# A change to a kernel

A Trainium2 kernel in raw Bass for eight cores. Each change is traced through the code before it is run; then its result is given, and at the end why.

## The inputs

From the reference program:

~~~python
kernel_name = 'mk_flamingo_gated_d4_seqx_r8_6dfb48'
~~~

The reference program's inputs, by name, type and shape, before any split over the cores:

~~~text
x: float32 [4, 512, 128]
ctx_1024: float32 [4, 77, 128]
mask_Bx1xSxS2_if1: int32 [4, 1, 512, 77]
mask_BxS2_bk0: bool [4, 77]
g_xattn: float32 [4]
g_ffn: float32 [4]
L0_xattn_qkv_w: float32 [384, 128]
L0_xattn_qkv_b: float32 [384]
L0_xattn_sa_out_w: float32 [128, 128]
L0_xattn_sa_out_b: float32 [128]
L0_xattn_in_proj_w: float32 [384, 128]
L0_xattn_in_proj_b: float32 [384]
L0_xattn_mha_out_w: float32 [128, 128]
L0_xattn_mha_out_b: float32 [128]
L0_xattn_lin1_w: float32 [512, 128]
L0_xattn_lin1_b: float32 [512]
L0_xattn_lin2_w: float32 [128, 512]
L0_xattn_lin2_b: float32 [128]
L0_xattn_ln1_g: float32 [128]
L0_xattn_ln1_b: float32 [128]
L0_xattn_ln2_g: float32 [128]
L0_xattn_ln2_b: float32 [128]
L0_xattn_ln3_g: float32 [128]
L0_xattn_ln3_b: float32 [128]
L0_ffn_gate_w: float32 [16, 128]
L0_ffn_gate_b: float32 [16]
L0_ffn_We1: float32 [16, 128, 64]
L0_ffn_be1: float32 [16, 64]
L0_ffn_We2: float32 [16, 64, 128]
L0_ffn_be2: float32 [16, 128]
L0_ffn_We3: float32 [16, 128, 64]
L0_ffn_be3: float32 [16, 64]
L0_ffn_ws1: float32 [128, 128]
L0_ffn_bs1: float32 [128]
L0_ffn_ws2: float32 [128, 128]
L0_ffn_bs2: float32 [128]
L0_ffn_ws3: float32 [128, 128]
L0_ffn_bs3: float32 [128]
L1_xattn_Wv: float32 [8, 8]
L1_xattn_Wk: float32 [8, 8]
L1_xattn_Wq: float32 [8, 8]
L1_xattn_Wo: float32 [128, 128]
L1_xattn_bo: float32 [128]
L1_ffn_gate_w: float32 [8, 128]
L1_ffn_gate_b: float32 [8]
L1_ffn_W1: float32 [8, 128, 512]
L1_ffn_b1: float32 [8, 512]
L1_ffn_W2: float32 [8, 512, 128]
L1_ffn_b2: float32 [8, 128]
L2_xattn_ln_x_w: float32 [128]
L2_xattn_ln_x_b: float32 [128]
L2_xattn_ln_l_w: float32 [128]
L2_xattn_ln_l_b: float32 [128]
L2_xattn_Wq: float32 [128, 512]
L2_xattn_Wkv: float32 [128, 1024]
L2_xattn_q_scale: float32 [64]
L2_xattn_k_scale: float32 [64]
L2_xattn_Wo: float32 [512, 128]
L2_xattn_ln_o_w: float32 [128]
L2_xattn_ln_o_b: float32 [128]
L2_ffn_gate_w: float32 [8, 128]
L2_ffn_expert_bias: float32 [8]
L2_ffn_w1: float32 [8, 128, 352]
L2_ffn_w2: float32 [8, 352, 128]
L2_ffn_w3: float32 [8, 128, 352]
L3_xattn_Wq1: float32 [128, 128]
L3_xattn_Wk1: float32 [128, 128]
L3_xattn_Wv1: float32 [128, 128]
L3_xattn_Wq2: float32 [128, 128]
L3_xattn_Wk2: float32 [128, 128]
L3_xattn_Wv2: float32 [128, 128]
L3_xattn_fc1_w: float32 [128, 128]
L3_xattn_fc1_b: float32 [128]
L3_xattn_fc2_w: float32 [128, 128]
L3_xattn_fc2_b: float32 [128]
L3_xattn_ln1_g: float32 [128]
L3_xattn_ln1_b: float32 [128]
L3_xattn_ln2_g: float32 [128]
L3_xattn_ln2_b: float32 [128]
L3_xattn_ln3_g: float32 [128]
L3_xattn_ln3_b: float32 [128]
L3_ffn_W_fc: float32 [512, 128]
L3_ffn_b_fc: float32 [512]
L3_ffn_A_fc: float32 [16, 128]
L3_ffn_B_fc: float32 [512, 16]
L3_ffn_W_proj: float32 [128, 512]
L3_ffn_b_proj: float32 [128]
L3_ffn_A_proj: float32 [16, 512]
L3_ffn_B_proj: float32 [128, 16]
~~~

## The kernel

This version passes the check below. Parts that the changes do not touch are left out, as marked.

~~~python
from contextlib import ExitStack
import concourse.bass as bass
from concourse import mybir
F32 = mybir.dt.float32
I32 = mybir.dt.int32
U8 = mybir.dt.uint8
U16 = mybir.dt.uint16
BF16 = mybir.dt.bfloat16
ALU = mybir.AluOpType
ACT = mybir.ActivationFunctionType
AX = mybir.AxisListType
P = 128
B, T, S2 = 4, 512, 77
NT = T // P
HALF = T // 2
CORES = 8
J = 2
OWN, OTHER = 0, 1
PAIR, ALONE = (OWN, OTHER), (OWN,)
# ... lines 20 to 26 stand in the diff
          + [f"l2_q{c}" for c in range(4)] + [f"l2_k{c}" for c in range(4)] + [f"l2_v{c}" for c in range(4)]
          + [f"l2_o{c}" for c in range(4)]
# ... lines 29 to 39 left out
PAIR_NORMS = ["l0_in", "l0_1", "l0_2", "l0_3", "l0_moe", "l1_in", "l1_moe"]
OWN_NORMS = ["l2_lat", "l2_out", "l2_moe", "l3_in", "l3_1"]
# ... lines 42 to 49 left out
class Order:
    def __init__(self, *pair, own=()):
        self.pair, self.own = list(pair), list(own)
    def __call__(self, name, j=J - 1):
# ... lines 54 to 59 stand in the diff
    def tag(self, ins):
        ins.then_inc(self.s, 1)
        self.n += 1
    def settle(self):
        if self.n:
            self.eng.wait_ge(self.s, self.n)
    def link(self, ins):
        self.tag(ins)
        self.settle()
def flamingo_kernel(nc, x, ctx_t, ctx_k, attn_mask, key_mask, earlier, half, gates, blocks, cols, rows, consts, picks, own_values,
                    gate16, be2, l1_gate, l2_gate, We1, We2, We3, W1, W2, w1, w2, w3, A_fc, B_fc, A_proj, B_proj, out):
    with ExitStack() as ctx:
# ... lines 72 to 76 left out
        def sem(name):
            if name not in semaphores:
                semaphores[name] = ctx.enter_context(nc.semaphore(name))
            return semaphores[name]
        psum = ctx.enter_context(nc.psum_tensor("psum", [P, 8, 512], F32))
        def bank(j, k):
            return psum[:, 4 * j + k, :]
# ... lines 84 to 91 left out
        be2_sb = sb("be2_sb", [3 * 16, P])
        we1_sb = sb("we1_sb", [P, 16, 64])
        we3_sb = sb("we3_sb", [P, 16, 64])
        we2_sb = sb("we2_sb", [P, 8, P])
# ... lines 96 to 106 left out
        gated_bias = sb("gated_bias", [P, 2])
        lora_sb = sb("lora_sb", [16, 2, 512 + P])
        def blk(name):
            return blocks_sb[:, BLOCKS.index(name), :]
        def col(name):
            i = COLS.index(name)
            return cols_sb[:, i:i + 1]
# ... lines 114 to 121 left out
        def pair_pick(p):
            return picks_sb[0:48, P + 8 + p * P:P + 8 + (p + 1) * P].bitcast(BF16)
        XT = [sb(f"XT{j}", [P, T]) for j in range(J)]
        FA = [sb(f"FA{j}", [P, T]) for j in range(J)]
        FB = [sb(f"FB{j}", [P, T]) for j in range(J)]
        FC = [sb(f"FC{j}", [P, T]) for j in range(J)]
# ... lines 128 to 135 left out
        used = [0]
        def take(n, rows_=P):
            a = arena[0:rows_, used[0]:used[0] + n]
            used[0] += n
            assert used[0] <= 15104, used[0]
            return a
# ... lines 142 to 147 left out
        loaded_l0_moe = sem("loaded_l0_moe")
# ... lines 149 to 159 left out
        ROUNDS = [(0, 1), (B - 1, B - 2)]
# ... lines 161 to 181 left out
            nc.vector.tensor_copy(blk("l1_q"), psum[:, 1, 0:P]).then_inc(folded, 1)
# ... lines 183 to 195 left out
        def stages_of(r):
            LAST = r == len(ROUNDS) - 1
            def rsem(name):
                return sem(f"{name}_{r}")
# ... lines 200 to 227 left out
            def pe_keep_warm(dst, n):
                for _ in range(n):
                    nc.tensor.matmul(dst, picks_sb[:, 0:P].bitcast(BF16), picks_sb[:, 0:T].bitcast(BF16),
                                     start=True, stop=True)
# ... lines 232 to 261 left out
            def dve_norm_scale(dve, name, j):
                dve.wait_ge(norm_rstd, norm(name, j))
                for t in range(norm_tiles(name)):
                    nc.vector.tensor_scalar(XN[j][:, t, :], norm_bank(name, j, 3)[:, t * P:(t + 1) * P],
                                            mv[j][:, t, 0:1], rstd[j][:, t:t + 1],
                                            ALU.subtract, ALU.mult).then_inc(norm_xn, 1)
            def dve_norm(dve, ch, name):
                for j in lanes_of(name):
                    dve_norm_stats(dve, ch, name, j)
                for j in lanes_of(name):
                    dve_norm_scale(dve, name, j)
            def pool_norm(pool, name, lanes=None):
                n = norm_tiles(name)
                for j in lanes or lanes_of(name):
                    pool.wait_ge(norm_var, norm(name, j))
                    nc.gpsimd.tensor_tensor(rstd[j][:, 0:n], var[j][:, 0:n], minus_half[:, 0:n], ALU.pow)\
                        .then_inc(norm_rstd, 1)
            def act_norm(act, name, buf, g=None, b=None, lanes=None):
                for j in lanes or lanes_of(name):
                    act.wait_ge(norm_out, norm(name, j))
                    dst = buf[j][:, :] if name in PAIR_NORMS else buf[OWN][:, tokens(j)]
# ... lines 283 to 295 left out
            att_scores = rsem("att_scores")
            att_centred = rsem("att_centred")
            att_exps = rsem("att_exps")
            att_inv = rsem("att_inv")
            att_normed = rsem("att_normed")
# ... lines 301 to 306 stand in the diff
            FLAT = HU * S2
            CHUNKS = -(-FLAT // P)
            GROUP = 32
            UNITS_OF = {"l0": 2, "l1": 4}
            HEAD_DIM = {"l0": 16, "l1": 8}
            att_units = {"l0": [(j, t, 0) for j in range(J) for t in range(NT)],
                         "l1": [(j, 2 * tp + s, h) for j in range(J) for tp in range(NT // 2) for h in range(2)
                                for s in range(2)]}
            att_base = {"l0": 0, "l1": len(att_units["l0"])}
            used[0] = 0
            RING = 4
            weights = [take(CHUNKS * P) for _ in range(RING)]
            weights_t = [take(CHUNKS * 2 * P).rearrange("p (c q) -> p c q", q=2 * P) for _ in range(4)]
            k_feat = [take(S2) for _ in range(J)]
            row_max = [take(HU) for _ in range(RING)]
            row_sum = [take(HU) for _ in range(RING)]
            row_inv = [take(HU) for _ in range(RING)]
            ATT_END = used[0]
# ... lines 325 to 332 stand in the diff
                return psum[:, 4 * j:4 * j + 2, :].rearrange("p b n -> p (b n)")[:, 4 * P - P:4 * P + 4 * P]
            def pe_keys_values(j, keys, values):
                nc.tensor.matmul(bank(j, 0)[:, 0:S2], keys, ctxT[j][:, :], start=True, stop=True)
                for c in range(CHUNKS):
                    last = nc.tensor.matmul(flat_values(j)[:, c * P:(c + 1) * P], ctx_flat[j][:, c * P:(c + 1) * P],
                                            values, start=True, stop=True)
                return last
            def dve_own_values(j, layer):
                own = own_values_sb[:, ("l0", "l1").index(layer), :].bitcast(BF16)
                return nc.vector.tensor_tensor(v_flat[j].rearrange("p c f -> p (c f)"), flat_values(j), own, ALU.mult)
            def group_parts(layer, group):
                wide = GROUP // HEAD_DIM[layer] * S2
                half, g = (0, group) if layer == "l0" else divmod(group, 2)
                return half, range(g * wide // P, ((g + 1) * wide - 1) // P + 1)
            def score_banks(u):
# ... lines 348 to 358 stand in the diff
                    u = base + n
                    if layer == "l0" and n == len(units) // J:
                        pe.wait_ge(l0_act, l0_a("q", 1))
                    if n >= 2:
                        pe.wait_ge(att_centred, u - 1)
                    for q in range(2):
                        h = half * HU + 4 * q
                        dst = psum[:, 2 * (u % 2) + q, 0:4 * S2]
                        if layer == "l1":
                            nc.tensor.matmul(dst, picks_sb[:, 0:P].bitcast(BF16),
                                             blocked[j][:, t * S2:(t + 1) * S2].unsqueeze(1).to_broadcast([P, 4, S2]),
                                             start=True, stop=False)
# ... lines 371 to 399 stand in the diff
                for n in range(len(units)):
# ... lines 401 to 411 stand in the diff
                    u = base + n
                    act.wait_ge(att_centred, u + 1)
                    w = weights[u % RING][:, 0:FLAT]
# ... lines 415 to 420 left out
                for n in range(len(units)):
# ... lines 422 to 435 stand in the diff
                    u = base + n
                    w, m = weights[u % RING][:, 0:FLAT], row_max[u % RING]
                    s = score_banks(u)
                    dve.wait_ge(att_scores, u + 1)
                    if n >= RING:
                        dve.wait_ge(att_turned, u - RING + 1)
                    ch.link(nc.vector.tensor_reduce(m.rearrange("p (b h) -> p b h", b=2), s, AX.X, ALU.max))
# ... lines 443 to 448 stand in the diff
                    u = base + n
                    if n + 2 < len(units):
                        centre(n + 2)
# ... lines 452 to 466 stand in the diff
                        .then_inc(att_normed, 1)
                    if u - att_base[layer] in meanwhile:
                        meanwhile[u - att_base[layer]]()
            def att_halves(layer):
                return att_base[layer] + len(att_units[layer])
# ... lines 472 to 478 stand in the diff
            l0_d = Order("r1", "kv", "r2", "r3")
            used[0] = 0
            hidden = [take(4 * T) for _ in range(J)]
            def l0_attn_pe(pe):
# ... lines 483 to 507 left out
                pe.wait_ge(l0_act, l0_a("q", 0))
                pe.wait_ge(l0_dve, l0_d("kv", 0))
                att_pe(pe, "l0", FB, lambda: pe.wait_ge(l0_dve, l0_d("kv", 1)))
                for j in range(J):
                    pe.wait_ge(l0_act, l0_a("ca", j))
                    nc.tensor.matmul(bank(j, 2), blk("l0_mo"), FC[j][:, :], start=True, stop=True).then_inc(l0_prod, 1)
                for j in range(J):
                    pe.wait_ge(l0_dve, l0_d("r2", j))
# ... lines 516 to 537 stand in the diff
                    act.wait_ge(l0_prod, l0_p("kv", j))
                    nc.scalar.activation(k_feat[j], bank(j, 0)[:, 0:S2], ACT.Identity, bias=col("l0_bk"))\
                        .then_inc(l0_act, 1)
                act_norm(act, "l0_1", FA, "ln1_g", "ln1_b")
                for j in range(J):
                    act.wait_ge(l0_prod, l0_p("q", j))
                    nc.scalar.activation(FB[j][:, :], bank(j, 3), ACT.Identity, bias=col("l0_bq")).then_inc(l0_act, 1)
# ... lines 545 to 549 left out
                for j in range(J):
                    act.wait_ge(l0_prod, l0_p("up", j))
                    for c in range(4):
                        last = nc.scalar.activation(hidden[j][:, c * T:(c + 1) * T], bank(j, c), ACT.Relu,
                                                    bias=col(f"l0_bup{c}"))
                    last.then_inc(l0_act, 1)
                act_norm(act, "l0_3", FA, "ln3_g", "ln3_b")
            def l0_attn_dve(dve, ch):
# ... lines 558 to 583 left out
                for j in range(J):
                    dve.wait_ge(l0_prod, l0_p("mo", j))
# ... lines 586 to 600 stand in the diff
                for j in range(J):
                    nc.gpsimd.memset(ctx_flat[j][:, FLAT:], 0.0)
                    nc.gpsimd.tensor_copy(by_head(ctx_flat[j][:, 0:FLAT]),
                                          ctxT[j][:, :].unsqueeze(1).to_broadcast([P, HU, S2])).then_inc(ctx_flat_made, 1)
# ... lines 605 to 608 left out
            route_e = rsem("route_e")
            route_x = rsem("route_x")
            route = Order("l0", own=("l1", "l2"))
# ... lines 612 to 626 left out
            def route_exp(act, name, n, js=PAIR):
                act.wait_ge(route_e, route(name, js[-1]))
                l = every(js, both_logit)[:, :, 0:n]
                nc.scalar.activation(l, l, ACT.Exp).then_inc(route_x, len(js))
# ... lines 631 to 672 left out
            def turned(dst, n):
                return dst.bitcast(BF16)[0:3 * n, 0:T]
            def pe_turn_combine(pe, dst, j, n):
                for t in range(NT):
                    i = (j * NT + t) * 3 * n
                    last = nc.tensor.transpose(turned(dst, n)[:, t * P:(t + 1) * P], both_parts[:, i:i + 3 * n],
# ... lines 679 to 783 stand in the diff
                sc, s16 = both_score[:, :, :], both_score[:, :, :].rearrange("p t (g i) -> p (t g) i", i=4)
# ... lines 785 to 798 left out
                ch.link(nc.vector.tensor_scalar(group_a, group_a, 1.0, -LOW, ALU.subtract, ALU.mult))
# ... lines 800 to 829 stand in the diff
            l1_a = Order("k", "ca")
            l1_dve = rsem("l1_dve")
            l1_keys = rsem("l1_keys")
            def l1_head_keys(eng, j):
                return eng.tensor_tensor(k_heads[j].rearrange("p (h s) -> p h s", s=S2),
                                         k_feat[j].unsqueeze(1).to_broadcast([P, 16, S2]),
                                         const("heads8").unsqueeze(2).to_broadcast([P, 16, S2]), ALU.mult)
            def l1_out_bank(j):
                return psum[:, 4, :] if LAST and j == OTHER else bank(j, 2) if not LAST else psum[:, 6, :]
            def l1_out_pe(pe, j):
                pe.wait_ge(l1_act, l1_a("ca", j))
                nc.tensor.matmul(l1_out_bank(j), blk("l1_o"), FC[j][:, :], start=True, stop=True).then_inc(l1_prod, 1)
            def l1_heads_act(act, j):
                act.wait_ge(att_pv, att_base["l1"] + len(att_units["l1"]) // J * (j + 1))
                nc.scalar.activation(FC[j][:, :], psum[:, 6 + j, :], ACT.Copy).then_inc(l1_act, 1)
            def l1_add_dve(dve, j):
                dve.wait_ge(l1_prod, l1_p("o", j))
# ... lines 847 to 869 stand in the diff
                def own_norm_in():
# ... lines 871 to 883 stand in the diff
                    act_norm(act, "l1_moe", FA, lanes=(OWN,))
# ... lines 885 to 911 stand in the diff
            E8 = 8
            EARLY = 7
            l1m_prod = rsem("l1m_prod")
            l1m_p = Order("gate", own=("count", "turn"))
            l1m_route = rsem("l1m_route")
# ... lines 917 to 930 left out
            before = sb("before", [P, 2, NT + 1, E8])
# ... lines 932 to 1227 left out
                def values(kc, bank_):
                    lhs = FB[j][:, key_cols(kc)] if kc < 4 else kv_ctx[:, :]
                    nc.tensor.matmul(psum[0:key_rows(kc), bank_, :], lhs, blk4("l2_v0"),
                                     start=True, stop=True).then_inc(l2_v, 1)
# ... lines 1232 to 1550 left out
                def back(n):
                    e, c = n // HC, n % HC
                    m = hid_rows(c)
                    pe.wait_ge(l2m_hid, n + 1)
                    nc.tensor.matmul(psum[:, 6, :], l2w2_sb[0:m, e, c, :], m2_hid[n % 2][0:m, :],
                                     start=(e == 0 and c == 0), stop=(e == E8 - 1 and c == HC - 1)).then_inc(l2m_back, 1)
# ... lines 1557 to 1945 left out
        L0_MOE_LOADS = [
            (gate16_sb[:, :], gate16)] + [
            (be2_sb[k * 16:(k + 1) * 16, :], be2) for k in range(3)] + [
            (we1_sb[:, :, :], We1.rearrange("e d i -> d e i")), (we3_sb[:, :, :], We3.rearrange("e d i -> d e i")),
            (we2_sb[:, :, :], We2.rearrange("(p two) i d -> (two i) p d", two=2))]
# ... lines 1951 to 1963 left out
        SP, PE, ACTIVATION, DVE, POOL = range(5)
# ... lines 1965 to 2089 left out
    for core in range(CORES):
# ... lines 2091 to 2106 left out
~~~

## The check

Each version is built for the chip and then run in the instruction-level simulator with its race detector on. The run must end, and the outputs must be finite and agree with the reference within bounds. A version can fail by a data race, a semaphore race, a deadlock, NaN or inf, wrong values, a read of memory that it has not written, or a refusal by the build. The simulator fills memory that was never written with NaN and refuses most reads of bytes that still belong to an earlier tile. The race detector takes semaphore waits and drains, with what follows from them, as order. Queue order serves between TensorE's matmuls and transposes, except in the row-tile case below; on another engine it does not order a compute instruction's write after an earlier compute instruction's read, whatever the distance. It also counts as data races, when nothing orders them, two engines on one PSUM bank and 32-partition quadrant, reads included; two matmuls from different row tiles of one tiling mode into one bank and quadrant; and two Pool instructions in which different Q7 cores both read or both write the same 16 partitions, the cores being counted from each operand's start partition. A wait on an engine's compute instruction covers its earlier compute instructions. Most reads of SBUF or PSUM bytes last written under another tensor's name are refused, padding included.

## Change 1, to the kernel above

~~~diff
--- before.py
+++ after.py
@@ -20,7 +20,7 @@
 EPS = 1e-5
 LOW = -1e30
 CAP = 320
-PAIR_WARM, OWN_WARM, HALF_WARM = 13, 8, 5
+PAIR_WARM, OWN_WARM, HALF_WARM, L0_WARM, FFN_WARM = 13, 8, 5, (4, 6, 4), (4, 2)
 BLOCKS = (["l0_v", "l0_sa", "l0_q", "l0_k", "l0_mv", "l0_mo"] + [f"l0_up{c}" for c in range(4)]
           + [f"l0_down{c}" for c in range(4)] + ["l0_s1", "l0_s3", "l0_s2"]
           + ["l1_q", "l1_k", "l1_v", "l1_o"]
@@ -54,6 +54,11 @@
         if name in self.pair:
             return self.pair.index(name) * J + j + 1
         return len(self.pair) * J + self.own.index(name) + 1
+class Steps:
+    def __init__(self, *steps):
+        self.steps = list(steps)
+    def __call__(self, name, j=0):
+        return self.steps.index((name, j)) + 1
 class Chain:
     def __init__(self, eng, s):
         self.eng, self.s, self.n = eng, s, 0
@@ -301,6 +306,8 @@
             att_turned = rsem("att_turned")
             att_moved = rsem("att_moved")
             att_pv = rsem("att_pv")
+            att_last_normed = sem("att_last_normed")
+            att_last_moved = sem("att_last_moved")
             ctx_flat_made = rsem("ctx_flat_made")
             att_padded = rsem("att_padded")
             HU = 8
@@ -325,8 +332,9 @@
             KEPT = 15104 - J * (2 * HU * S2 + 2 * CHUNKS * P)
             used[0] = max(ATT_END, KEPT)
             k_heads = [take(2 * HU * S2) for _ in range(J)]
+            v_flat = [take(CHUNKS * P).rearrange("p (c f) -> p c f", f=P) for _ in range(J)]
             ctx_flat = [take(CHUNKS * P) for _ in range(J)]
-            v_flat = [take(CHUNKS * P).rearrange("p (c f) -> p c f", f=P) for _ in range(J)]
+            CTX_AT = used[0] - J * CHUNKS * P
             mask_in = [FC[j][:, 0:NT * S2].bitcast(I32) for j in range(J)]
             blocked = [sb(f"blocked{j}", [P, NT * S2], BF16)[:, :] for j in range(J)]
             def flat_values(j):
@@ -348,11 +356,18 @@
                 return psum[:, 2 * (u % 2):2 * (u % 2) + 2, 0:4 * S2].rearrange("p b (h s) -> p b h s", s=S2)
             def by_bank(w):
                 return w.rearrange("p (b h s) -> p b h s", b=2, s=S2)
-            def turned_chunks():
-                return psum[:, 4:6, :].rearrange("p b n -> p (b n)")[:, 0:CHUNKS * P]
+            def turned_chunks(layer, n):
+                first = 2 * ((att_base[layer] + n + 1) % 2) if n == len(att_units[layer]) - 2 else 4
+                return psum[:, first:first + 2, :].rearrange("p b n -> p (b n)")[:, 0:CHUNKS * P]
+            def att_done(layer, n):
+                return att_base[layer] - (layer == "l1") + n + 1
+            def tile_ends(layer):
+                if layer == "l0":
+                    return {n: n % NT for n in range(J * NT)}
+                return {n: att_units["l1"][n][1] for n in range(len(att_units["l1"])) if att_units["l1"][n][2] == 1}
             def by_head(w):
                 return w.rearrange("p (h s) -> p h s", s=S2)
-            def att_pe(pe, layer, Q, second_batch, meanwhile={}):
+            def att_pe(pe, layer, Q, second_batch, meanwhile={}, begins=None):
                 units, base, ub = att_units[layer], att_base[layer], UNITS_OF[layer]
                 def scores(n):
                     j, t, half = units[n]
@@ -371,29 +386,44 @@
                         last = nc.tensor.matmul(dst, Q[j][:, t * P:(t + 1) * P], k_heads[j][:, h * S2:(h + 4) * S2],
                                                 start=(layer == "l0"), stop=True)
                     last.then_inc(att_scores, 1)
+                ends, last_unit = tile_ends(layer), len(units) - 1
                 def turn(n):
                     u = base + n
-                    pe.wait_ge(att_normed, u + 1)
-                    if n >= 1:
-                        pe.wait_ge(att_moved, u)
+                    if n == last_unit:
+                        pe.wait_ge(att_last_normed, 2 * r + 1 + (layer == "l1"))
+                        pe.wait_ge(att_moved, att_done(layer, n - 2))
+                    else:
+                        pe.wait_ge(att_normed, att_done(layer, n))
+                        if 1 <= n < last_unit - 1:
+                            pe.wait_ge(att_moved, att_done(layer, n - 1))
                     for c in range(CHUNKS):
-                        last = nc.tensor.transpose(turned_chunks()[:, c * P:(c + 1) * P],
+                        last = nc.tensor.transpose(turned_chunks(layer, n)[:, c * P:(c + 1) * P],
                                                    weights[u % RING][:, c * P:(c + 1) * P], ident)
                     last.then_inc(att_turned, 1)
-                def outputs_of(b):
-                    j, t, _ = units[ub * b]
-                    pe.wait_ge(att_moved, base + ub * (b + 1))
+                def outputs_of(n):
+                    j, t = units[n][0], ends[n]
+                    b = n // ub
+                    if n >= last_unit - 1:
+                        pe.wait_ge(att_last_moved, 2 * r + 1 + (layer == "l1"))
+                    if n == last_unit:
+                        pe.wait_ge(att_moved, att_done(layer, n - 1))
+                    elif n == last_unit - 1:
+                        pe.wait_ge(att_moved, att_done(layer, n - 1))
+                    else:
+                        pe.wait_ge(att_moved, att_done(layer, n))
                     parts_of = [group_parts(layer, g) for g in range(P // GROUP)]
                     for i in range(max(len(chunks) for _, chunks in parts_of)):
                         for g, (half, chunks) in enumerate(parts_of):
                             if i < len(chunks):
                                 rows_ = slice(g * GROUP, (g + 1) * GROUP)
                                 w = weights_t[(b * ub // 2 + half) % 4]
-                                last = nc.tensor.matmul(psum[rows_, 6 + j, t * P:(t + 2) * P],
-                                                        v_flat[j][:, chunks[i], rows_], w[:, chunks[i], :],
+                                last = nc.tensor.matmul(psum[rows_, 6 + j, t * P:(t + 1) * P],
+                                                        v_flat[j][:, chunks[i], rows_], w[:, chunks[i], t % 2 * P:(t % 2 + 1) * P],
                                                         start=(i == 0), stop=(i == len(chunks) - 1))
-                    last.then_inc(att_pv, ub)
+                    last.then_inc(att_pv, ub // 2)
                 for n in range(RING):
+                    if n == 2 and begins:
+                        begins()
                     scores(n)
                 second_batch()
                 pe.wait_ge(att_padded, 1 if layer == "l0" else 2)
@@ -401,11 +431,16 @@
                     if n + RING < len(units):
                         scores(n + RING)
                     turn(n)
-                    if n >= ub and n % ub == 0:
-                        outputs_of(n // ub - 1)
+                    if n - 1 in ends:
+                        outputs_of(n - 1)
                     if n in meanwhile:
                         meanwhile[n]()
-                outputs_of(len(units) // ub - 1)
+                outputs_of(last_unit)
+            def turned_home(n):
+                return weights_t[n // 2 % 4][:, :, n % 2 * P:(n % 2 + 1) * P]
+            def tile_outputs(layer, n):
+                ub = UNITS_OF[layer]
+                return att_base[layer] + ub * (n // ub) + ub // 2 * (n % 2 + 1)
             def att_act(act, layer, scale, second_norm=None, meanwhile={}):
                 units, base = att_units[layer], att_base[layer]
                 def exps(n):
@@ -422,14 +457,16 @@
                     u, g, s = base + n, n // 2, n % 2
                     if n + RING - 1 < len(units):
                         exps(n + RING - 1)
+                    if n == len(units) - 2:
+                        continue
                     act.wait_ge(att_turned, u + 1)
                     if g >= 4:
-                        act.wait_ge(att_pv, base + 2 * (g - 4) + 2)
-                    nc.scalar.activation(weights_t[g % 4][:, :, s * P:(s + 1) * P],
-                                         turned_chunks().rearrange("p (c q) -> p c q", q=P), ACT.Copy).then_inc(att_moved, 1)
+                        act.wait_ge(att_pv, tile_outputs(layer, n - 8))
+                    nc.scalar.activation(turned_home(n), turned_chunks(layer, n).rearrange("p (c q) -> p c q", q=P), ACT.Copy)\
+                        .then_inc(att_moved, 1)
                     if n in meanwhile:
                         meanwhile[n]()
-            def att_dve(dve, ch, layer, second_batch, meanwhile={}):
+            def att_dve(dve, ch, layer, second_batch, meanwhile={}, begins=None):
                 units, base = att_units[layer], att_base[layer]
                 def centre(n):
                     j, t, half = units[n]
@@ -443,6 +480,8 @@
                     nc.vector.tensor_tensor(by_bank(w), s, m.rearrange("p (b h) -> p b h", b=2).unsqueeze(3)
                                             .to_broadcast([P, 2, 4, S2]), ALU.subtract).then_inc(att_centred, 1)
                 centre(0)
+                if begins:
+                    begins()
                 centre(1)
                 second_batch()
                 for n in range(len(units)):
@@ -452,15 +491,26 @@
                     dve.wait_ge(att_exps, u + 1)
                     ch.link(nc.vector.tensor_reduce(row_sum[u % RING], by_head(weights[u % RING][:, 0:FLAT]), AX.X, ALU.add))
                     if n >= RING:
-                        dve.wait_ge(att_normed, u - RING + 1)
+                        dve.wait_ge(att_normed, att_done(layer, n - RING))
                     nc.vector.reciprocal(row_inv[u % RING], row_sum[u % RING]).then_inc(att_inv, 1)
                     if n in meanwhile:
                         meanwhile[n]()
+                n = len(units) - 1
+                w = by_head(weights[(base + n) % RING][:, 0:FLAT])
+                ch.settle()
+                dve.wait_ge(att_inv, base + n + 1)
+                nc.vector.tensor_tensor(w, w, row_inv[(base + n) % RING].unsqueeze(2).to_broadcast([P, HU, S2]), ALU.mult)\
+                    .then_inc(att_last_normed, 1)
+                dve.wait_ge(att_turned, base + n)
+                if n - 1 >= 8:
+                    dve.wait_ge(att_pv, tile_outputs(layer, n - 1 - 8))
+                nc.vector.tensor_copy(turned_home(n - 1), turned_chunks(layer, n - 1).rearrange("p (c q) -> p c q", q=P))\
+                    .then_inc(att_last_moved, 1)
             def att_pool(pool, layer, meanwhile={}):
                 for u in range(RING):
                     last = nc.gpsimd.memset(weights[u][:, FLAT:], 0.0)
                 last.then_inc(att_padded, 1)
-                for u in range(att_base[layer], att_base[layer] + len(att_units[layer])):
+                for u in range(att_base[layer], att_base[layer] + len(att_units[layer]) - 1):
                     pool.wait_ge(att_inv, u + 1)
                     w = by_head(weights[u % RING][:, 0:FLAT])
                     nc.gpsimd.tensor_tensor(w, w, row_inv[u % RING].unsqueeze(2).to_broadcast([P, HU, S2]), ALU.mult)\
@@ -472,7 +522,8 @@
             x_new = rsem("x_new")
             x_blk = Order("l0_attn", "l0_moe", "l1_attn", "l1_moe", "l2_attn", "l2_moe", own=("l3_attn", "l3_ffn"))
             l0_prod = rsem("l0_prod")
-            l0_p = Order("sa", "kv", "q", "mo", "up", "down")
+            l0_p = Steps(*[(n, j) for n in ("sa", "kv", "q", "mo") for j in range(J)],
+                         ("up", 0), ("up", 1), ("down", 0), ("down", 1))
             l0_act = rsem("l0_act")
             l0_a = Order("k", "q", "ca", "up")
             l0_dve = rsem("l0_dve")
@@ -516,22 +567,32 @@
                     pe_norm_in(pe, "l0_2", j, FB[j][:, :])
                 for j in range(J):
                     pe_norm_out(pe, "l0_2", j)
-                for j in range(J):
+                def up(j):
                     pe.wait_ge(norm_T, norm("l0_2", j))
                     for c in range(4):
                         last = nc.tensor.matmul(bank(j, c), blk(f"l0_up{c}"), FA[j][:, :], start=True, stop=True)
                     last.then_inc(l0_prod, 1)
-                for j in range(J):
-                    pe.wait_ge(l0_act, l0_a("up", j))
-                    for c in range(4):
+                def down(j, chunks):
+                    if chunks[0] == 0:
+                        pe.wait_ge(l0_act, l0_a("up", j))
+                    for c in chunks:
                         last = nc.tensor.matmul(bank(j, 0), blk(f"l0_down{c}"), hidden[j][:, c * T:(c + 1) * T],
                                                 start=(c == 0), stop=(c == 3))
-                    last.then_inc(l0_prod, 1)
-                for j in range(J):
+                    if chunks[-1] == 3:
+                        last.then_inc(l0_prod, 1)
+                def third_norm(j):
                     pe.wait_ge(l0_dve, l0_d("r3", j))
-                    pe_norm_in(pe, "l0_3", j, FB[j][:, :])
-                for j in range(J):
-                    pe_norm_out(pe, "l0_3", j)
+                    pe_norm_in(pe, "l0_3", j, FB[j][:, :], 0)
+                up(0)
+                up(1)
+                down(0, (0, 1, 2, 3))
+                down(1, (0,))
+                third_norm(0)
+                down(1, (1, 2, 3))
+                pe_keep_warm(bank(1, 2), FFN_WARM[0])
+                pe_norm_out(pe, "l0_3", 0)
+                third_norm(1)
+                pe_keep_warm(bank(1, 2), FFN_WARM[1])
             def l0_attn_act(act):
                 act_norm(act, "l0_in", FA)
                 for j in range(J):
@@ -586,15 +647,26 @@
                     nc.vector.scalar_tensor_tensor(FB[j][:, :], bank(j, 2), col("l0_bmo"), FA[j][:, :],
                                                    ALU.add, ALU.add).then_inc(l0_dve, 1)
                 dve_norm(dve, ch, "l0_2")
-                for j in range(J):
+                def third_sum(j):
                     dve.wait_ge(l0_prod, l0_p("down", j))
                     nc.vector.scalar_tensor_tensor(FB[j][:, :], bank(j, 0), col("l0_bdown"), FA[j][:, :],
                                                    ALU.add, ALU.add).then_inc(l0_dve, 1)
-                dve_norm(dve, ch, "l0_3")
-                for j in range(J):
+                def to_x(j):
                     dve.wait_ge(norm_T, norm("l0_3", j))
                     nc.vector.scalar_tensor_tensor(XT[j][:, :], FA[j][:, :], tg_sb[:, 0:1], XT[j][:, :],
                                                    ALU.mult, ALU.add).then_inc(x_new, 1)
+                third_sum(0)
+                dve_norm_stats(dve, ch, "l0_3", 0)
+                dve_norm_scale(dve, "l0_3", 0)
+                third_sum(1)
+                to_x(0)
+                dve_norm_stats(dve, ch, "l0_3", 1)
+                dve_norm_stats(dve, ch, "l0_moe", 0)
+                dve_norm_scale(dve, "l0_3", 1)
+                dve_norm_scale(dve, "l0_moe", 0)
+                to_x(1)
+                dve_norm_stats(dve, ch, "l0_moe", 1)
+                dve_norm_scale(dve, "l0_moe", 1)
             def l0_attn_pool(pool):
                 pool_norm(pool, "l0_in")
                 pool.wait_ge(ctx_in, 16 * 2 * J * (r + 1))
@@ -679,105 +751,139 @@
                                                picks_sb[:, 0:P].bitcast(BF16))
                 return last
             used[0] = 0
-            combine_t = [take(T, 48).bitcast(BF16)[:, 0:T] for _ in range(J)]
+            combine_t = [take(T // 2, 48).bitcast(BF16) for _ in range(J)]
             combine_f = [take(T, 48) for _ in range(J)]
-            m0_gate = [take(T) for _ in range(J)]
-            m0_mid = [take(T) for _ in range(J)]
-            m0_hid = [take(T) for _ in range(J)]
-            m0_lin = [take(T) for _ in range(J)]
-            L0_EARLY = 6
-            m0_early = [take(T) for _ in range(L0_EARLY)]
+            m0_mid = [None, [take(T) for _ in range(8)]]
             pair_sums = take(4 * JT * 6)
             group_sc = take(4 * JT)
             group_a = take(4 * JT)
             group_b = take(4 * JT)
+            m0_mid[0] = [take(T) for _ in range(8)]
+            m0_gate = [take(T) for _ in range(2)]
+            m0_lin = [take(T) for _ in range(2)]
+            m0_shared = [FC[j][:, :] for j in range(J)]
+            m0_hid = [FB[0][:, :], FB[1][:, :], FC[0][:, :], FC[1][:, :]]
+            assert used[0] <= CTX_AT
             PAIRS = 8
             l0m_prod = rsem("l0m_prod")
-            l0m_p = Order("gate", "turn", "y")
+            l0m_p = Order("gate", "turn")
             l0m_route = rsem("l0m_route")
             l0m_ct = rsem("l0m_ct")
             l0m_early = rsem("l0m_early")
             l0m_pair = rsem("l0m_pair")
             l0m_mid = rsem("l0m_mid")
             l0m_front = rsem("l0m_front")
-            l0m_silu = rsem("l0m_silu")
             l0m_hid = rsem("l0m_hid")
             l0m_back = rsem("l0m_back")
-            l0m_units = [(p, j) for p in range(PAIRS) for j in range(J)]
-            l0m_ahead = l0m_units[:L0_EARLY] + [(PAIRS, j) for j in range(J)]
+            l0m_products = [(p, j) for j in range(J) for p in (PAIRS, *range(PAIRS))]
+            SECOND, THIRD, TURN = 2, 9, 15
+            def product_banks(v):
+                slot = v % 2 if v < THIRD else (v - THIRD) % 3
+                return (bank(slot, 0), bank(slot, 1)) if slot < 2 else (bank(0, 2), bank(1, 2))
+            def product_waits(v):
+                return v - 1 if v < THIRD + 2 else v - 2
+            l0m_units = [(p, j) for j in range(J) for p in range(PAIRS)]
+            def spread_bank(u):
+                p, j = l0m_units[u]
+                return bank(j, (2, 0, 1)[p % 3])
             def l0_moe_pe(pe):
-                for j in range(J):
+                def norm_begins(j):
                     pe.wait_ge(x_new, x_blk("l0_attn", j))
-                    pe_norm_in(pe, "l0_moe", j, XT[j][:, :])
-                for j in range(J):
-                    pe_norm_out(pe, "l0_moe", j)
-                pe.wait_ge(loaded_l0_moe, 16 * len(L0_MOE_LOADS))
-                for j in range(J):
+                    pe_norm_in(pe, "l0_moe", j, XT[j][:, :], 0)
+                def gate(j):
                     pe.wait_ge(norm_T, norm("l0_moe", j))
                     pe_logits(pe, bank(j, 2), FA[j], gate16_sb[:, :], 16).then_inc(l0m_prod, 1)
-                def products(p, j):
+                def products(v):
+                    p, j = l0m_products[v]
                     if p < PAIRS:
                         w1_, w3_ = we1_sb[:, 2 * p:2 * p + 2, :], we3_sb[:, 2 * p:2 * p + 2, :]
                     else:
                         w1_, w3_ = blk("l0_s1"), blk("l0_s3")
-                    nc.tensor.matmul(bank(j, 0), w1_, FA[j][:, :], start=True, stop=True)
-                    return nc.tensor.matmul(bank(j, 1), w3_, FA[j][:, :], start=True, stop=True)
-                for v, (p, j) in enumerate(l0m_ahead):
-                    if v == L0_EARLY:
-                        for i in range(J):
-                            pe.wait_ge(l0m_route, i + 1)
-                            pe_turn_combine(pe, bank(i, 2), i, 16).then_inc(l0m_prod, 1)
-                    if v >= J:
-                        pe.wait_ge(l0m_pair, v - J + 1)
-                    products(p, j).then_inc(l0m_early, 1)
-                for j in range(J):
-                    pe.wait_ge(l0m_mid, len(l0m_ahead) - J + j + 1)
-                    nc.tensor.matmul(bank(j, 3), blk("l0_s2"), m0_hid[j], start=True, stop=False).then_inc(l0m_back, 1)
+                    if v >= 2:
+                        pe.wait_ge(l0m_pair, product_waits(v))
+                    if v == THIRD + 2:
+                        pe.wait_ge(route_e, route("l0", J - 1))
+                    gate_bank, lin_bank = product_banks(v)
+                    nc.tensor.matmul(gate_bank, w1_, FA[j][:, :], start=True, stop=True)
+                    nc.tensor.matmul(lin_bank, w3_, FA[j][:, :], start=True, stop=True).then_inc(l0m_early, 1)
+                def shared(j):
+                    pe.wait_ge(l0m_mid, l0m_products.index((PAIRS, j)) + 1)
+                    nc.tensor.matmul(bank(j, 3), blk("l0_s2"), m0_shared[j], start=True, stop=False).then_inc(l0m_back, 1)
                 def front(u):
                     p, j = l0m_units[u]
-                    if u < J:
+                    if p == 0:
                         pe.wait_ge(l0m_ct, j + 1)
+                    elif p < 3:
+                        pe.wait_ge(l0m_pair, len(l0m_products))
                     else:
-                        pe.wait_ge(l0m_hid, u - J + 1)
-                    last = nc.tensor.matmul(bank(j, 2), pair_pick(p), combine_t[j], start=True, stop=True)
-                    if u >= L0_EARLY:
-                        last = products(p, j)
-                    last.then_inc(l0m_front, 1)
+                        pe.wait_ge(l0m_hid, u - 2)
+                    nc.tensor.matmul(spread_bank(u), pair_pick(p), combine_t[j], start=True, stop=True).then_inc(l0m_front, 1)
                 def back(u):
                     p, j = l0m_units[u]
+                    if p == 0:
+                        nc.tensor.matmul(bank(j, 3), be2_sb[:, :], combine_f[j], start=False, stop=False)
                     pe.wait_ge(l0m_hid, u + 1)
-                    nc.tensor.matmul(bank(j, 3), we2_sb[:, p, :], m0_hid[j], start=False, stop=(p == PAIRS - 1))\
+                    nc.tensor.matmul(bank(j, 3), we2_sb[:, p, :], m0_hid[u % 4], start=False, stop=(p == PAIRS - 1))\
                         .then_inc(l0m_back, 1)
+                norm_begins(0)
+                pe_keep_warm(bank(1, 0), L0_WARM[0])
+                pe_norm_out(pe, "l0_3", 1)
+                pe_keep_warm(bank(1, 0), L0_WARM[1])
+                norm_begins(1)
+                pe_norm_out(pe, "l0_moe", 0)
+                pe_keep_warm(bank(1, 0), L0_WARM[2])
+                pe.wait_ge(loaded_l0_moe, 16 * len(L0_MOE_LOADS))
+                gate(0)
+                for v in range(SECOND):
+                    products(v)
+                pe_norm_out(pe, "l0_moe", 1)
+                products(SECOND)
+                gate(1)
+                for v in range(SECOND + 1, len(l0m_products)):
+                    products(v)
+                    if v == 5:
+                        shared(0)
+                    elif v == 14:
+                        shared(1)
+                    elif v == TURN:
+                        pe.wait_ge(l0m_pair, TURN)
+                        for j in range(J):
+                            pe.wait_ge(l0m_route, j + 1)
+                            pe_turn_combine(pe, bank(j, 2), j, 16).then_inc(l0m_prod, 1)
+                for u in range(2):
+                    front(u)
                 for u in range(len(l0m_units)):
-                    front(u)
-                    if u < J:
-                        nc.tensor.matmul(bank(u, 3), be2_sb[:, :], combine_f[u], start=False, stop=False)
-                    if u >= 1:
-                        back(u - 1)
-                pe_keys_values(0, blk("l1_q"), blk("l1_v")).then_inc(l1_prod, 1)
-                back(len(l0m_units) - 1)
+                    if u + 2 < len(l0m_units):
+                        front(u + 2)
+                    back(u)
+                    if u == PAIRS + 2:
+                        pe.wait_ge(x_new, x_blk("l0_moe", 0))
+                        pe_norm_in(pe, "l1_in", 0, XT[0][:, :], 0)
+                        pe_keys_values(0, blk("l1_q"), blk("l1_v")).then_inc(l1_prod, 1)
+                pe_norm_out(pe, "l1_in", 0)
             def l0_moe_act(act):
-                act_norm(act, "l0_moe", FA)
-                route_exp(act, "l0", 16)
-                for v, (p, j) in enumerate(l0m_ahead):
-                    if v == L0_EARLY:
+                act_norm(act, "l0_moe", FA, lanes=(0,))
+                for v, (p, j) in enumerate(l0m_products):
+                    if v == SECOND:
+                        act_norm(act, "l0_moe", FA, lanes=(1,))
+                    elif v == SECOND + 2:
+                        route_exp(act, "l0", 16)
+                    elif v == TURN + 1:
                         for i in range(J):
                             act.wait_ge(l0m_prod, l0m_p("turn", i))
-                            nc.scalar.activation(combine_f[i], turned(bank(i, 2), 16), ACT.Copy)
-                            nc.scalar.activation(combine_t[i], turned(bank(i, 2), 16), ACT.Copy).then_inc(l0m_ct, 1)
+                            nc.scalar.activation(combine_t[i], turned(bank(i, 2), 16), ACT.Copy)
+                            nc.scalar.activation(combine_f[i], turned(bank(i, 2), 16), ACT.Copy).then_inc(l0m_ct, 1)
                     act.wait_ge(l0m_early, v + 1)
-                    if v >= J:
-                        act.wait_ge(l0m_mid, v - J + 1)
-                    nc.scalar.activation(m0_gate[j], bank(j, 0), ACT.Silu, bias=col(f"be1_{p}" if p < PAIRS else "bs1"))
-                    nc.scalar.activation(m0_lin[j], bank(j, 1), ACT.Identity,
-                                         bias=col(f"be3_{p}" if p < PAIRS else "bs3")).then_inc(l0m_pair, 1)
-                for u, (p, j) in enumerate(l0m_units):
-                    if u >= L0_EARLY:
-                        act.wait_ge(l0m_front, u + 1)
-                        act.wait_ge(l0m_hid, u - J + 1)
-                        nc.scalar.activation(m0_gate[j], bank(j, 0), ACT.Silu, bias=col(f"be1_{p}")).then_inc(l0m_silu, 1)
+                    if v >= 2:
+                        act.wait_ge(l0m_mid, v - 1)
+                    name = f"_{p}" if p < PAIRS else ""
+                    gate_bank, lin_bank = product_banks(v)
+                    nc.scalar.activation(m0_gate[v % 2], gate_bank, ACT.Silu, bias=col("be1" + name if name else "bs1"))
+                    nc.scalar.activation(m0_lin[v % 2], lin_bank, ACT.Identity,
+                                         bias=col("be3" + name if name else "bs3")).then_inc(l0m_pair, 1)
+                l1_keys_act(act, 0)
+                act_norm(act, "l1_in", FA, lanes=(0,))
             def l0_moe_dve(dve, ch):
-                dve_norm(dve, ch, "l0_moe")
                 dve.wait_ge(l0m_prod, l0m_p("gate", J - 1))
                 route_centre(ch, "l0", lambda j: token_logits(bank(j, 2), 16), 16)
                 route_softmax(dve, ch, "l0", 16)
@@ -800,30 +906,35 @@
                 ch.link(nc.vector.tensor_tensor(s16, s16, group_a.unsqueeze(2).to_broadcast([P, 4 * JT, 4]), ALU.add))
                 choose_two(ch, sc, 16, const("first16"))
                 combine_two(ch, 16).then_inc(l0m_route, J)
-                for u, (p, j) in enumerate(l0m_units):
-                    if u < L0_EARLY:
-                        dve.wait_ge(l0m_mid, u + 1)
-                        mid = m0_early[u]
-                    else:
-                        mid = m0_mid[j]
-                        if p == PAIRS - 2:
-                            ch.tag(nc.vector.tensor_scalar(XT[j][:, :], XT[j][:, :], gated_bias[:, 0:1], None, ALU.add))
-                        dve.wait_ge(l0m_silu, u - L0_EARLY + 1)
-                        ch.link(nc.vector.scalar_tensor_tensor(mid, bank(j, 1), col(f"be3_{p}"), m0_gate[j],
-                                                               ALU.add, ALU.mult))
-                    dve.wait_ge(l0m_front, u + 1)
-                    dve.wait_ge(l0m_back, u + 1)
-                    nc.vector.tensor_tensor(m0_hid[j], bank(j, 2), mid, ALU.mult).then_inc(l0m_hid, 1)
                 for j in range(J):
-                    dve.wait_ge(l0m_back, len(l0m_units) + j + 1)
+                    ch.tag(nc.vector.tensor_scalar(XT[j][:, :], XT[j][:, :], gated_bias[:, 0:1], None, ALU.add))
+                def to_x(j):
+                    dve.wait_ge(l0m_back, J + PAIRS * (j + 1))
                     nc.vector.scalar_tensor_tensor(XT[j][:, :], bank(j, 3), tg_sb[:, 4:5], XT[j][:, :],
                                                    ALU.mult, ALU.add).then_inc(x_new, 1)
+                for u, (p, j) in enumerate(l0m_units):
+                    dve.wait_ge(l0m_mid, l0m_products.index((p, j)) + 1)
+                    dve.wait_ge(l0m_front, u + 1)
+                    if u >= 2:
+                        dve.wait_ge(l0m_back, J if u < 4 else J + u - 3)
+                    nc.vector.tensor_tensor(m0_hid[u % 4], spread_bank(u), m0_mid[j][p], ALU.mult).then_inc(l0m_hid, 1)
+                    if u == PAIRS + 1:
+                        to_x(0)
+                    elif u == PAIRS + 3:
+                        dve_norm_stats(dve, ch, "l1_in", 0)
+                    elif u == PAIRS + 5:
+                        dve_norm_scale(dve, "l1_in", 0)
+                l1_values_dve(dve, 0).then_inc(l1_dve, 1)
+                to_x(1)
             def l0_moe_pool(pool):
                 pool_norm(pool, "l0_moe")
-                for v, (p, j) in enumerate(l0m_ahead):
+                for v, (p, j) in enumerate(l0m_products):
                     pool.wait_ge(l0m_pair, v + 1)
-                    dst = m0_early[v] if p < PAIRS else m0_hid[j]
-                    nc.gpsimd.tensor_tensor(dst, m0_gate[j], m0_lin[j], ALU.mult).then_inc(l0m_mid, 1)
+                    dst = m0_mid[j][p] if p < PAIRS else m0_shared[j]
+                    nc.gpsimd.tensor_tensor(dst, m0_gate[v % 2], m0_lin[v % 2], ALU.mult).then_inc(l0m_mid, 1)
+                pool.wait_ge(l1_act, l1_a("k", 0))
+                l1_head_keys(nc.gpsimd, 0).then_inc(l1_keys, 1)
+                pool_norm(pool, "l1_in", (0,))
             l1_prod = rsem("l1_prod")
             l1_p = Order("kv", "o")
             l1_act = rsem("l1_act")
@@ -847,23 +958,22 @@
                 nc.vector.scalar_tensor_tensor(XT[j][:, :], l1_out_bank(j), tg_sb[:, 1:2], XT[j][:, :],
                                                ALU.mult, ALU.add).then_inc(x_new, 1)
             def l1_attn_pe(pe):
-                for j in range(J):
-                    pe.wait_ge(x_new, x_blk("l0_moe", j))
-                    pe_norm_in(pe, "l1_in", j, XT[j][:, :], warm=12)
-                    if j == 0:
-                        pe_keys_values(1, blk("l1_q"), blk("l1_v")).then_inc(l1_prod, 1)
+                def second_begins():
+                    pe.wait_ge(x_new, x_blk("l0_moe", 1))
+                    pe_norm_in(pe, "l1_in", 1, XT[1][:, :], 0)
+                    pe_keys_values(1, blk("l1_q"), blk("l1_v")).then_inc(l1_prod, 1)
                 def normed(j):
-                    pe_norm_out(pe, "l1_in", j)
-                    if j == 0:
-                        pe_keep_warm(bank(1, 2), 6)
+                    if j == 1:
+                        pe_norm_out(pe, "l1_in", j)
                     pe.wait_ge(norm_T, norm("l1_in", j))
                     pe.wait_ge(l1_dve, j + 1)
+                    pe.wait_ge(l1_keys, j + 1)
                 def second_batch():
                     normed(1)
-                    pe.wait_ge(l1_keys, 1)
+                    pe.wait_ge(l1_keys, 2)
                 normed(0)
                 if not LAST:
-                    att_pe(pe, "l1", FA, second_batch)
+                    att_pe(pe, "l1", FA, second_batch, begins=second_begins)
                     for j in range(J):
                         l1_out_pe(pe, j)
                     return
@@ -871,13 +981,16 @@
                     pe.wait_ge(x_new, x_blk("l1_attn", OWN))
                     pe_norm_in(pe, "l1_moe", OWN, XT[OWN][:, :])
                 att_pe(pe, "l1", FA, second_batch, {10: lambda: l1_out_pe(pe, OWN), 12: own_norm_in,
-                                                    15: lambda: pe_norm_out(pe, "l1_moe", OWN)})
+                                                    15: lambda: pe_norm_out(pe, "l1_moe", OWN)},
+                       second_begins)
+            def l1_keys_act(act, j):
+                act.wait_ge(l1_prod, l1_p("kv", j))
+                nc.scalar.activation(k_feat[j], bank(j, 0)[:, 0:S2], ACT.Copy).then_inc(l1_act, 1)
             def l1_attn_act(act):
-                for j in range(J):
-                    act.wait_ge(l1_prod, l1_p("kv", j))
-                    nc.scalar.activation(k_feat[j], bank(j, 0)[:, 0:S2], ACT.Copy).then_inc(l1_act, 1)
-                act_norm(act, "l1_in", FA, lanes=(0,))
-                att_act(act, "l1", 1.0 / float(P) ** 0.5, lambda: act_norm(act, "l1_in", FA, lanes=(1,)),
+                def second_norm():
+                    l1_keys_act(act, 1)
+                    act_norm(act, "l1_in", FA, lanes=(1,))
+                att_act(act, "l1", 1.0 / float(P) ** 0.5, second_norm,
                         {9: lambda: l1_heads_act(act, OWN)} if LAST else {})
                 if LAST:
                     l1_heads_act(act, OTHER)
@@ -885,27 +998,32 @@
                 else:
                     for j in range(J):
                         l1_heads_act(act, j)
+            def l1_values_dve(dve, j):
+                dve.wait_ge(l1_act, l1_a("k", j))
+                return dve_own_values(j, "l1")
             def l1_attn_dve(dve, ch):
-                for j in range(J):
-                    dve_norm_stats(dve, ch, "l1_in", j)
-                def values(j):
-                    dve_norm_scale(dve, "l1_in", j)
-                    dve.wait_ge(l1_act, l1_a("k", j))
-                    return dve_own_values(j, "l1")
-                ch.tag(values(0))
-                l1_head_keys(nc.vector, 0).then_inc(l1_dve, 1)
+                def bias(j):
+                    ch.tag(nc.vector.tensor_scalar(XT[j][:, :], XT[j][:, :], gated_bias[:, 1:2], None, ALU.add))
+                def second_begins():
+                    dve_norm_stats(dve, ch, "l1_in", 1)
                 def second_batch():
-                    values(1).then_inc(l1_dve, 1)
-                    for j in range(J):
-                        ch.tag(nc.vector.tensor_scalar(XT[j][:, :], XT[j][:, :], gated_bias[:, 1:2], None, ALU.add))
+                    dve_norm_scale(dve, "l1_in", 1)
+                    l1_values_dve(dve, 1).then_inc(l1_dve, 1)
+                    if LAST:
+                        bias(OWN)
                 att_dve(dve, ch, "l1", second_batch,
                         {11: lambda: l1_add_dve(dve, OWN), 13: lambda: dve_norm_stats(dve, ch, "l1_moe", OWN),
-                         14: lambda: dve_norm_scale(dve, "l1_moe", OWN)} if LAST else {})
+                         14: lambda: dve_norm_scale(dve, "l1_moe", OWN)} if LAST else {}, second_begins)
+                bias(OTHER)
                 if not LAST:
+                    bias(OWN)
+                    ch.settle()
                     for j in range(J):
                         l1_add_dve(dve, j)
+                else:
+                    ch.settle()
             def l1_attn_pool(pool):
-                pool_norm(pool, "l1_in")
+                pool_norm(pool, "l1_in", (1,))
                 pool.wait_ge(l1_act, l1_a("k", 1))
                 l1_head_keys(nc.gpsimd, 1).then_inc(l1_keys, 1)
                 att_pool(pool, "l1", {13: lambda: pool_norm(pool, "l1_moe", (OWN,))} if LAST else {})
~~~

### Trace

1. The diff in order.
- Warm-up constants `L0_WARM` and `FFN_WARM`; class `Steps`.
- New semaphores `att_last_normed`, `att_last_moved`; `v_flat` and `ctx_flat` swapped in the arena, with `CTX_AT`.
- `turned_chunks(layer, n)` moves the next-to-last unit of a layer to score banks; `att_done`, `tile_ends`.
- `att_pe`: outputs per token tile, `att_pv` in half steps. `att_act` skips one move; `att_dve` makes the last normalisation and the skipped move; `att_pool` stops one unit early.
- `l0_p` becomes `Steps`; `up`, `down` and `third_norm` are split on PE, and `third_sum`/`to_x` on DVE.
- l0 MoE: new arena layout, `l0m_products` (18 entries), `product_banks`, `product_waits`, `spread_bank`, four hidden buffers, new loops on PE, ACT, DVE and Pool.
- l1: lane 0 starts inside l0 MoE; lane 1 starts in `begins`; key heads go to Pool; the bias adds move.

2. Arena. HU=8 and S2=77 give FLAT=616, CHUNKS=5. ATT_END = 2560 + 5120 + 154 + 96 = 7930. KEPT = 15104 − 2·(1232+1280) = 10080. `k_heads` ends at 12544, `v_flat` at 13824, `ctx_flat` at 15104, so `CTX_AT` = 13824. MoE: 512 + 1024 + 4096 + 192 + 96 + 4096 + 1024 + 1024 = 12064 words with 8 lane-tiles. `assert used[0] <= CTX_AT` holds. `ctx_flat` survives the MoE.

3. Does `k_heads[0]` (10080..11312) overwrite live MoE data? It overlaps `m0_gate` (10016..11040) and part of `m0_lin`. Pool writes it after `pool.wait_ge(l1_act, l1_a("k", 0))`. ACT's `l1_keys_act` waits on a PE increment made after `x_new` of lane 0, long after all products were multiplied. `k_feat[0]` at 7680 lies in `m0_mid[0]`; `to_x(0)` follows all lane 0 reads, and PE waits on its increment. Closed.

4. Attention tail, l0, units 0..7. Pool normalises units 0..6, so `att_normed` reaches 7; DVE does unit 7 and raises `att_last_normed`. ACT skips n=6, so `att_moved` reaches 7, with `att_done("l0", 7)` = 8 never asked. `turn(7)` asks `att_done(5)` = 6. `outputs_of(6)` asks `att_last_moved` and `att_done(5)`; `outputs_of(7)` asks `att_done(6)` = 7, which ACT reaches by moving n=7. DVE's wait `att_turned` ≥ 7 comes from `turn(6)`, which needs `att_normed` 7 only. No cycle.

5. `turned_chunks("l0", 6)` is banks 2 and 3, where the scores of unit 7 stood. DVE centres unit 7 at n=5, before the `att_inv` increment of unit 6, and `att_normed` 7 follows that. The banks are free. For l1, base 8: `att_done` = n+8, Pool gives 7+15 = 22, and `att_pv` gains 2 per tile for 8 tiles, ending at 24 as `l1_heads_act` expects.

6. Output matmuls now write `psum[rows_, 6 + j, t*P:(t+1)*P]`, with `start=(i == 0)` for each tile. By the Trainium skill's page on PSUM, `first_mm` clears bits over the bank and written quadrants, not data. The previous tile of that bank is finished by then, so its values stay. Four groups use four separate quadrants. Closed.

7. l0 feed-forward. `down(1, (0,))` opens a group in bank(1,0); `pe_keep_warm` writes bank(1,2), a different bank, after `l0_act` "up" for lane 1. Later `pe_keep_warm(bank(1, 0), ...)` comes after `third_norm(1)` waited `l0_d("r3", 1)`, which is DVE's read of that bank. Closed on printed lines; the norm helpers on PE are left out.

8. Product ring. `l0m_products` is j=0: shared, 0..7 (v=0..8), then j=1: shared, 0..7 (v=9..17). Slots from `slot = v % 2 if v < THIRD else (v - THIRD) % 3` with THIRD=9:
- v=0..8: 0,1,0,1,0,1,0,1,0.
- v=9..17: 0,1,2,0,1,2,0,1,2.
Slot 0 is banks (0,0),(0,1); slot 1 is (1,0),(1,1); slot 2 is (0,2),(1,2).
At v=4 slot 0 was last used by v=2. `product_waits(4)` = 3 means that ACT finished v=0,1,2. Correct.

9. What happens at the change of period? v=8 uses slot 0 and v=9 uses slot 0 again. Releasing v=8 requires `l0m_pair` ≥ 9. `return v - 1 if v < THIRD + 2 else v - 2` gives 8 for v=9, which only covers v=0..7. ACT reads v=8 by `nc.scalar.activation(m0_gate[v % 2], gate_bank, ACT.Silu, ...)` from bank(0,0) and then bank(0,1), and only then raises `l0m_pair` to 9.

10. Can another wait order `products(9)` after those reads? Between `products(8)` and `products(9)` PE executes nothing: `shared(0)` is at v=5, `shared(1)` at v=14, the turn at v=15. The `route_e` wait is at v=11. `gate(1)` is before v=3. Inside `products(9)` there is only `pe.wait_ge(l0m_pair, 8)`. ACT on its side waits `l0m_early` ≥ 9 (product 8 done) and `l0m_mid` ≥ 7, neither of which holds PE back. So PE writes bank(0,0), all partitions, with no order against ACT's read. The PSUM page of the Trainium skill makes a TensorE write with a ScalarE read in one bank and quadrant a collision. The wait `l0m_pair` = 8 is met just when ACT turns to v=8, so the two overlap in practice.

11. v=10: slot 1, last used by v=7, needs 8, waits 9: safe. v=11: slot 2 waits on `route_e`, so the logits of both lanes are consumed. v=12: slot 0 last used by v=9, needs 10, waits 10. v=14 and v=16 follow the same pattern. Only v=9 breaks the release rule among product-to-product reuses.

12. Turned combine. After `products(15)`, PE waits `l0m_pair` ≥ 15 (v=14 read) and writes the transposes in bank(0,2) and bank(1,2). ACT reads them at v=16 before its own pair increment 17. `products(17)` uses slot 2, the same two banks, and waits only `l0m_pair` ≥ 15, already met; `l0m_ct` is not waited for until `front(0)`. PE can overwrite `turned(bank(i, 2), 16)` while ACT copies it: a second unordered pair.

13. Remaining MoE places. `m0_mid[j][p]` is separate for each unit. `m0_hid[u % 4]` is guarded by back waits: u=4 waits `J + 1` = 3, back of u=0 done. u=2 writes `FC[0]`, also `m0_shared[0]`; `l0m_back` ≥ 2 covers both shared matmuls. `spread_bank` for p≥3 waits `l0m_hid` ≥ u−2, which covers u−3, the last user. These close.

14. Weighing: arena, operands and attention counts give no build refusal or cycle. The first fault met is v=9 against the ACT read of v=8 on bank(0,0); the product 17 against combine copies fault follows. Both are missing order on every schedule, and the detector names this a race before any output is compared. The forecast is a data race in the first round of l0 MoE.

Verdict before the run: it fails with a data race (chance of passing: 3 in 100).

### Result

The version failed with a data race.

~~~text
PsumBankConflict: PSUM bank conflict (core 0): Activation READ(psum) and the earlier PE WRITE(psum) both use PSUM bank 0, partitions 0-31, and nothing orders them: the earlier instruction is PE instruction #306 and engine Activation is only synchronized with PE instructions through #305.
Prior Instruction I-903 :  PE Matmult wait:S[l0m_pair_0]>=8 out=[dt.float32@psum_set:[[4096, 128], [1, 512]]] in=[dt.float32@FA1_set:[[512, 128], [1, 512]], dt.float32@blocks_sb_set+1792:[[6784, 128], [1, 128]]] start_tensor_calc=True stop_tensor_calc=True tile_size=(128, 128) tile_position=(0, 0) 
Current Instruction I-3217 : ACT Activation wait:S[l0m_mid_0]>=7 out=[dt.float32@arena_set+10016:[[15104, 128], [1, 512]]] in=[dt.float32@psum_set:[[4096, 128], [1, 512]], dt.float32@cols_sb_set+24:[[98, 128], [1, 1]], 1, 0] func=ActivationFunctionType.Silu 
~~~

## Trying a fix

Steps 9 and 10 hold: PE's I-903, waiting `l0m_pair_0` >= 8, is `products(9)`; ACT's I-3217, waiting `l0m_mid_0` >= 7, reads v=8 in bank 0. An odd `THIRD` breaks the alternation. Ten restores it; with `TURN` 16 it also cures step 12.

~~~diff
--- before.py
+++ after.py
@@ -777,5 +777,5 @@
             l0m_back = rsem("l0m_back")
             l0m_products = [(p, j) for j in range(J) for p in (PAIRS, *range(PAIRS))]
-            SECOND, THIRD, TURN = 2, 9, 15
+            SECOND, THIRD, TURN = 2, 10, 16
             def product_banks(v):
                 slot = v % 2 if v < THIRD else (v - THIRD) % 3
~~~

Products 9, 10 and 11 now take slots 1, 0, 1 and wait for 8, 9, 10 pairs, exactly their last readers. Slot 2 serves 12 and 15; `route_e` guards 12, and the turn waits for 16 pairs. Products 16 and 17 use slots 0 and 1, so the copies before pair 18 stay untouched. No space changes, and no cycle appears. The remaining risk is a fault hidden later, in the lane 0 start of l1 or its attention tail. Chance of passing: 72 in 100.

The patched version failed with a data race.

~~~text
RaceCondition: Single-core race (core 0)
WRITE(arena) without proper synchronization with prior op READ(arena) which is Pool instruction #48, but this WRITE is only synchronized with Pool instructions through #47.
Prior Instruction I-188 :  PL TensorTensor wait:S[l0m_pair_0]>=17 out=[dt.float32@arena_set+4608:[[15104, 128], [1, 512]]] in=[dt.float32@arena_set+10016:[[15104, 128], [1, 512]], dt.float32@arena_set+11040:[[15104, 128], [1, 512]]] op=AluOpType.mult  update:S[l0m_mid_0]++1
Current Instruction I-192 :  PL TensorTensor wait:S[l1_act_0]>=1 out=[dt.float32@arena_set+10080:[[15104, 128], [1, 1232]]] in=[dt.float32@arena_set+7680:[[15104, 128], [0, 16], [1, 77]], dt.float32@consts_sb_set+520:[[1078, 128], [1, 16], [0, 77]]] op=AluOpType.mult  update:S[l1_keys_0]++1
Prior Instruction Traceback:
  File 
~~~

### A second try, on top of the first

The PSUM fault is gone; another that it hid now shows. Pool #48, I-188, is v=16: it waits for 17 pairs and reads `m0_gate[0]` at 10016..10528. Pool's I-192, lane 0's `l1_head_keys`, writes `k_heads[0]` at 10080..11312. Its wait on `l1_act_0` leads to ACT, whose last `act.wait_ge(l0m_mid, v - 1)` asks 16: Pool through #47, v=15. PE's `l1_prod` follows hidden unit 10, which needs only 13. Queue order does not order this write after Pool's own reads, so v=16 and v=17, reading `m0_gate[1]` and `m0_lin[1]`, stay uncovered. Moving `l1_head_keys` for lane 0 from DVE to Pool inside l0 MoE set it off. Pool must wait for all 18 of its `l0m_mid` increments. The same wait precedes `k_heads[1]`, which overlaps both `m0_lin` buffers.

~~~diff
--- before.py
+++ after.py
@@ -933,4 +933,5 @@
                     dst = m0_mid[j][p] if p < PAIRS else m0_shared[j]
                     nc.gpsimd.tensor_tensor(dst, m0_gate[v % 2], m0_lin[v % 2], ALU.mult).then_inc(l0m_mid, 1)
+                pool.wait_ge(l0m_mid, len(l0m_products))
                 pool.wait_ge(l1_act, l1_a("k", 0))
                 l1_head_keys(nc.gpsimd, 0).then_inc(l1_keys, 1)
~~~

The 18 increments all come from earlier Pool products, each waiting only for its `l0m_pair`, so the new wait cannot close a cycle, and it covers every gate and linear read before `k_heads[0]` is written. The semaphore is per round, so round 1 counts alike. Neither the arena nor PSUM changes. A further hidden fault may still stand in lane 0's early norm, the l1 attention tail or the left-out helpers. Chance of passing: 73 in 100.

The patched version passed the check.

The pass bears out both halves: `THIRD` at 10 and `TURN` at 16 take the ring reuse away, and the wait for 18 `l0m_mid` increments orders the head keys. No run tested `TURN` alone, and the patched version was not run on a chip. This cures the faults and keeps the change. Slot 2 is first used at v=12 instead of v=11, and the turn comes one product later. The second try names only the move of `l1_head_keys` to Pool as what set off the second race; the new arena layout was needed for it too.

## Why change 1 failed

The deciding rule for the first fault is in the stated check: two engines on one bank and quadrant need an order. The Trainium skill's PSUM page agrees. Before the change each lane kept its own two banks, and `pe.wait_ge(l0m_pair, v - J + 1)` always covered v−2, their last user.

A chip would be harmed when the accesses overlap: the PSUM page says the hardware does not arbitrate, raises `PSUM_COLLISION` and returns wrong data to the reader (not run).

The second fault falls under another rule of the check: outside TensorE, queue order does not order a compute instruction's write after an earlier compute instruction's read, whatever the distance. Before the change the MoE buffers ended at word 9504, below `k_heads` at 10080, so the head keys overwrote nothing that the products read. The change's layout runs to 12064 and puts `m0_gate` and `m0_lin` over `k_heads`. DVE also wrote lane 0's head keys then, after waits on `l0m_mid` and `l0m_back` that covered all eight Pool products. A Pool compute instruction that overwrites what an earlier Pool compute instruction read needs a wait that covers that read, on Pool's own count or on a count that follows from it, or an explicit drain of Pool between the two. Both Pool instructions here run over the same 128 partitions, and no run shows that a chip would be harmed by this second fault.

The trace in hindsight. The forecast of a data race was right. Steps 8 to 10 decided it.

Step 3 is false in "long after all products were multiplied" and in its "Closed". The run after the first try showed the race on `k_heads[0]`, which also overlaps `m0_lin[0]`, read by v=16. The patched version adds `pool.wait_ge(l0m_mid, len(l0m_products))`.

Step 12's second fault is sound, but no run reported it. In the patched version v=17 takes slot 1, last used by v=14, and the turn writes slot 2's banks after 16 pairs, which cover v=15.

Step 13 closes the spread banks too soon, since it checks only p≥3. `front(0)` writes `bank(0, 2)`, the gate bank of v=17 in the failing version, after waiting only for `l0m_ct` ≥ 1, which ACT raises before it reads v=17. That is a further unordered pair (not run). The patched version removes it by moving v=17 to slot 1.

Step 7 rested partly on left-out helpers; the first message does not settle them.

To carry over. When a bank ring changes its period partway, list slot, last user and waited count for each entry on both sides of the switch and for any side use of the ring's banks. When a buffer takes over arena bytes, count how many earlier reads the wait chain really covers, including reads on the same Pool queue.
